# A change to a kernel

A Trainium2 kernel in raw Bass. Each change is traced through the code before it is run; then its result is given, and at the end why.

## The inputs

From the reference program:

~~~python
kernel_name = 'mk_cond_resid_d2_seqx_r4_0b37c4'
~~~

The reference program's inputs, by name, type and shape:

~~~text
x: float32 [8, 256, 256]
cond_1024: float32 [8, 256]
L0_cond_weight: float32 [256, 256]
L1_cond_Wxz: float32 [256, 256]
L1_cond_bxz: float32 [256]
L1_cond_Whz: float32 [256, 256]
L1_cond_bhz: float32 [256]
L1_cond_Wxr: float32 [256, 256]
L1_cond_bxr: float32 [256]
L1_cond_Whr: float32 [256, 256]
L1_cond_bhr: float32 [256]
L1_cond_Wxh: float32 [256, 256]
L1_cond_bxh: float32 [256]
L1_cond_Whh: float32 [256, 256]
L1_cond_bhh: float32 [256]
L1_cond_Whq: float32 [256, 256]
L1_cond_bhq: float32 [256]
~~~

## The kernel

This version passes the check below. Lines that stand in the diff are not repeated here, as marked.

~~~python
import concourse.bass as bass
from concourse import mybir
from contextlib import ExitStack
def modulated_linear_then_gru(
    nc: bass.Bass,
    x_cm: bass.AP,
    cond_cm: bass.AP,
    w_mod_cm: bass.AP,
    w_in_cm: bass.AP,
    w_rec_cm: bass.AP,
    w_out_cm: bass.AP,
    gate_bias: bass.AP,
    z_bias: bass.AP,
    out_bias: bass.AP,
    out: bass.AP,
):
    fp32 = mybir.dt.float32
    bf16 = mybir.dt.bfloat16
    ALU = mybir.AluOpType
    ACT = mybir.ActivationFunctionType
    P = 128
    KC = x_cm.shape[1]
    C = P * KC
    B = cond_cm.shape[2]
# ... lines 25 to 32 stand in the diff
    GC = T * B // GROUPS
    PARTS = 3
    Z_GROUPS = PARTS + 1
    R, Z, G = 0, 1, 2
    EPS = 1e-8
    SCALE = float(C) ** -0.5
    ctx = ExitStack()
    with ctx:
        def sb(name, shape, dt=fp32):
            return ctx.enter_context(nc.sbuf_tensor(name, shape, dt))
        def pb(name):
            return ctx.enter_context(nc.psum_tensor(name, [P, 512], fp32))
# ... lines 45 to 61 stand in the diff
        ys = sb("ys", [P, KC, B])
        ys_sq = sb("ys_sq", [P, KC, B])
        w_mod_sq = sb("w_mod_sq", [P, KC, C])
        d_sq = sb("d_sq", [P, KC, B])
        minus_half = sb("minus_half", [P, KC, B])
        d = sb("d", [P, KC, B])
        xs = sb("xs", [P, KC, T, B])
        lin = sb("lin", [P, KC, T, B])
        PART = 3 * B
        hidden = sb("hidden", [P, KC, SLOTS, PARTS * PART])
        r_hidden = sb("r_hidden", [P, KC, PARTS, B])
# ... lines 73 to 82 stand in the diff
        def h_word(k, slot, part=0):
            return hidden[:, k, slot, PART * part + 2:PART * (part + 1):3]
        def h_parts(k, slot, lo, hi):
            return hidden_bf[:, k, slot, 2 * PART * lo + 5:2 * PART * hi:6]
        def rh_parts(k, lo, hi):
            return r_hidden_bf[:, k, 2 * B * lo + 1:2 * B * hi:2]
        chunk_bank = [[pb(f"chunk_bank{p}{k}") for k in range(KC)] for p in range(2)]
        z_bank = pb("z_bank")
        z_rec_bank = pb("z_rec_bank")
        y_bank = pb("y_bank")
        r_bank = pb("r_bank")
        r_gate = [bank[:, KC * BC:KC * BC + B] for bank in (r_bank, z_bank)]
        lin_bank = [[r_bank, y_bank], chunk_bank[1]]
        def pre(parity, gate, m, lo, hi):
            if gate == Z:
                return z_bank[:, m * BC + lo * B:m * BC + hi * B]
            at = 0 if gate == R else BC
            return chunk_bank[parity][m][:, at + lo * B:at + hi * B]
        ld_cond, ld_wmod, ld_bias, ld_bq = sem("ld_cond"), sem("ld_wmod"), sem("ld_bias"), sem("ld_bq")
        ld_zbias = sem("ld_zbias")
        ld_x = [sem(f"ld_x{i}") for i in range(GROUPS)]
        ld_win, ld_wrec, ld_wout = sem("ld_win"), sem("ld_wrec"), sem("ld_wout")
        dve_step = sem("dve_step")
        ys_ready = sem("ys_ready")
        wsq_ready = sem("wsq_ready")
        dsq_ready = sem("dsq_ready")
        d_sq_ready = sem("d_sq_ready")
# ... lines 110 to 122 stand in the diff
        lin_ready = sem("lin_ready")
        x1_ready = sem("x1_ready")
        y_ready = sem("y_ready")
        res_ready = sem("res_ready")
        stored = [sem(f"stored{q}") for q in range(2)]
        pre_r = [sem(f"pre_r{k}") for k in range(KC)]
        z_seeded = sem("z_seeded")
        rec_z = sem("rec_z")
        pre_g = [sem(f"pre_g{k}") for k in range(KC)]
        r_ready = [sem(f"r_ready{k}") for k in range(KC)]
        g_ready = [sem(f"g_ready{k}") for k in range(KC)]
        rh_ready = [sem(f"rh_ready{k}") for k in range(KC)]
        rh_rest = [sem(f"rh_rest{k}") for k in range(KC)]
        rh_rest2 = [sem(f"rh_rest2{k}") for k in range(KC)]
        pre_z = sem("pre_z")
        h_ready = [sem(f"h_ready{k}") for k in range(KC)]
        h_rest = [sem(f"h_rest{k}") for k in range(KC)]
        h_rest2 = [sem(f"h_rest2{k}") for k in range(KC)]
        block = ctx.enter_context(nc.Block())
        @block.sync
        def _(sp):
            sp.dma_start(cond[:, :, :], cond_cm).then_inc(ld_cond, 16)
            for q in range(2):
                sp.sem_inc(stored[q], 16)
            for k in range(KC):
                sp.sem_inc(g_ready[k], 1)
            sp.dma_start(x[:, :, 0:GC], x_cm[:, :, 0:GC]).then_inc(ld_x[0], 16)
            sp.dma_start(w_rec[:, :, :, :], w_rec_cm).then_inc(ld_wrec, 16)
            for i in range(1, GROUPS):
                at = slice(i * GC, (i + 1) * GC)
                sp.dma_start(x[:, :, at], x_cm[:, :, at]).then_inc(ld_x[i], 16)
                if i == 1:
# ... lines 155 to 209 stand in the diff
            nc.scalar.activation(w_part[0][:, :, :, :], w_rec[:, :, :, :], ACT.Copy).then_inc(part_ready, 1)
            act.wait_ge(rest_ready, 1)
            nc.scalar.activation(w_part[1][:, :, :, :], w_rec_rest[:, :, :, :], ACT.Copy).then_inc(part_ready, 1)
            def seed_z(parity, j):
                nc.scalar.activation(
# ... lines 215 to 235 stand in the diff
            def own(ins):
                done[0] += 1
                ins.then_inc(dve_step, 1)
                dve.wait_ge(dve_step, done[0])
            def split_h(slot, t1):
                for k in range(KC):
                    dve.wait_ge(h_ready[k], t1)
                    nc.vector.tensor_tensor(h_word(k, slot, 1), h_word(k, slot), h_parts(k, slot, 0, 1), ALU.subtract
                                            ).then_inc(h_rest[k], 1)
                for k in range(KC):
                    dve.wait_ge(h_rest[k], t1)
                    nc.vector.tensor_tensor(h_word(k, slot, 2), h_word(k, slot, 1), h_parts(k, slot, 1, 2), ALU.subtract
                                            ).then_inc(h_rest2[k], 1)
                nc.vector.tensor_copy(hidden[:, :, slot, 4:4 + PART:3], h_word(every_chunk, slot))
            dve.wait_ge(ld_cond, 16)
            own(nc.vector.tensor_scalar(ys[:, :, :], cond[:, :, :], SCALE, None, ALU.mult))
            nc.vector.tensor_tensor(ys_sq[:, :, :], ys[:, :, :], ys[:, :, :], ALU.mult).then_inc(ys_ready, 1)
            dve.wait_ge(ld_wmod, 16)
            nc.vector.tensor_tensor(w_mod_sq[:, :, :], w_mod[:, :, :], w_mod[:, :, :], ALU.mult).then_inc(wsq_ready, 1)
            def scale_x(i):
                dve.wait_ge(ld_x[i], 16)
                steps = slice(i * T // GROUPS, (i + 1) * T // GROUPS)
                for k in range(KC):
                    mul = nc.vector.tensor_tensor(
                        xs[:, k, steps, :], x[:, k, i * GC:(i + 1) * GC].rearrange("p (t b) -> p t b", b=B),
                        ys[:, k, :].unsqueeze(1).to_broadcast([P, T // GROUPS, B]), ALU.mult)
                mul.then_inc(xs_ready, 1)
            def modulate(i):
                dve.wait_ge(linp_ready, i + 1)
                steps = slice(i * T // GROUPS, (i + 1) * T // GROUPS)
                for k in range(KC):
                    mul = nc.vector.tensor_tensor(
                        lin[:, k, steps, :], lin_bank[i % 2][k][:, :].rearrange("p (t b) -> p t b", b=B),
                        d[:, k, :].unsqueeze(1).to_broadcast([P, T // GROUPS, B]), ALU.mult)
                mul.then_inc(lin_ready, 1)
            def take_z(parity, m):
                nc.vector.tensor_scalar(z_in[:, parity, m, :, :].rearrange("p s b -> p (s b)"),
                                        z_bank[:, m * BC:(m + 1) * BC], bias_z[:, m:m + 1], None, ALU.add)
            scale_x(0)
            dve.wait_ge(dsq_ready, 1)
            nc.vector.tensor_scalar(d_sq[:, :, :], z_rec_bank[:, 0:KC * B].rearrange("p (k b) -> p k b", k=KC),
                                    EPS, None, ALU.add).then_inc(d_sq_ready, 1)
            for k in range(KC):
                nc.vector.tensor_copy(h_word(k, SLOTS - 1), cond[:, k, :]).then_inc(h_ready[k], 1)
# ... lines 280 to 286 stand in the diff
                                    ALU.subtract).then_inc(rest_ready, 1)
# ... lines 288 to 301 stand in the diff
            modulate(2)
            dve.wait_ge(ld_zbias, 16)
            own(nc.vector.tensor_tensor(bias_z[:, :], z_bx_bh[:, 0, :], z_bx_bh[:, 1, :], ALU.add))
            modulate(3)
            dve.wait_ge(in0_ready, 1)
            for m in range(KC):
                take_z(0, m)
            for m in range(KC):
                at = (m * Z_GROUPS + PARTS) * B
                seed = nc.vector.tensor_scalar(z_rec_bank[:, at:at + B], z_bank[:, m * BC:m * BC + B],
# ... lines 312 to 363 stand in the diff
                for k in range(KC):
                    mm = nc.tensor.matmul(cols, w[:, k, m * P:(m + 1) * P], moving(k),
                                          start=(first and k == 0), stop=True, skip_group_check=True)
                return mm
# ... lines 368 to 420 stand in the diff
                                        start=first, stop=True, skip_group_check=True)
            pe.wait_ge(ys_ready, 1)
            pe.wait_ge(wsq_ready, 1)
# ... lines 424 to 429 stand in the diff
                if i >= 2:
                    pe.wait_ge(lin_ready, i - 1)
                for m in range(KC):
                    mm = product(lin_bank[i % 2][m][:, :], w_mod, m,
                                 lambda k: xs[:, k, i * T // GROUPS:(i + 1) * T // GROUPS, :]
                                 .rearrange("p t b -> p (t b)"), True)
# ... lines 436 to 450 stand in the diff
            def gate_products(gate, t, p, j, parts, ready, bank1_read, rest, rest2, done):
                def products(m, k, w_parts, part):
                    for wp in range(w_parts):
                        mm = rec(pre(p, gate, m, j, j + 1), gate, m, k, wp, parts(k, part, part + 1))
                    return mm
                pe.wait_ge(ready[0], t + 1)
                products(0, 0, 3, 0)
                pe.wait_ge(bank1_read, t + 1)
                products(1, 0, 3, 0)
                pe.wait_ge(ready[1], t + 1)
                products(0, 1, 3, 0)
                products(1, 1, 3, 0)
                for k in range(KC):
                    pe.wait_ge(rest[k], t + 1)
                    products(0, k, 2, 1)
                pe.wait_ge(rest2[0], t + 1)
                products(0, 0, 1, 2)
                products(1, 0, 2, 1)
                pe.wait_ge(rest2[1], t + 1)
                products(0, 1, 1, 2).then_inc(done[0], 1)
# ... lines 471 to 500 stand in the diff
            mm.then_inc(y_ready, 1)
def kernel(**inputs):
    import numpy as np
    import concourse.bacc as bacc
    from concourse.bass_utils import run_bass_kernel_spmd
    def channel_major(a):
        return np.ascontiguousarray(np.asarray(a).T.reshape(-1, 128, a.shape[0]).transpose(1, 0, 2))
    x = np.asarray(inputs["x"])
    nb, nt, nch = x.shape
    w = {g: (inputs[f"L1_cond_Wx{g}"], inputs[f"L1_cond_Wh{g}"]) for g in "rzh"}
    gate_bias = np.zeros((96, 2, nch), x.dtype)
    for i, g in enumerate("rh"):
        for row in (0, 32, 64):
            gate_bias[row, i] = inputs[f"L1_cond_bx{g}"]
            gate_bias[row + 1, i] = inputs[f"L1_cond_bh{g}"]
    arrays = {
        "x_cm": channel_major(x.transpose(1, 0, 2).reshape(nt * nb, nch)),
        "cond_cm": channel_major(inputs["cond_1024"]),
        "w_mod_cm": channel_major(np.asarray(inputs["L0_cond_weight"]).T),
        "w_in_cm": np.ascontiguousarray(np.stack([channel_major(w[g][0]) for g in "rzh"], 1)),
        "w_rec_cm": np.ascontiguousarray(np.stack([channel_major(w[g][1]) for g in "rzh"], 1)),
        "w_out_cm": channel_major(inputs["L1_cond_Whq"]),
        "gate_bias": gate_bias,
        "z_bias": np.ascontiguousarray(np.stack(
            [inputs[f"L1_cond_b{a}z"].reshape(-1, 128).T for a in "xh"], 1)),
        "out_bias": np.ascontiguousarray(np.asarray(inputs["L1_cond_bhq"]).reshape(-1, 128).T),
    }
    nc = bacc.Bacc("TRN2", target_bir_lowering=False, num_devices=1)
    args = [nc.dram_tensor(k, a.shape, mybir.dt.from_np(a.dtype), kind="ExternalInput").ap() for k, a in arrays.items()]
    out = nc.dram_tensor("out_cm", (128, nch // 128, (nt + 16) * nb), mybir.dt.from_np(x.dtype), kind="ExternalOutput").ap()
    modulated_linear_then_gru(nc, *args, out)
    got = run_bass_kernel_spmd(nc, [arrays], core_ids=[0]).results[0]["out_cm"]
    return np.ascontiguousarray(got[:, :, 16 * nb:].reshape(128, nch // 128, nt, nb).transpose(3, 2, 1, 0).reshape(nb, nt, nch))
~~~

## The check

Each version is built for the chip and then run in the instruction-level simulator with its race detector on. The run must end, and the outputs must be finite and agree with the reference within bounds. A version can fail by a data race, a semaphore race, a deadlock, NaN or inf, wrong values, a read of memory that it has not written, or a refusal by the build. The simulator fills memory that was never written with NaN and refuses most reads of bytes that still belong to an earlier tile.

## Change 1, to the kernel above

~~~diff
--- before.py
+++ after.py
@@ -25,8 +25,6 @@
     T = x_cm.shape[2] // B
     BLOCK = 16
     BC = BLOCK * B
-    BODY = 4 * BLOCK
-    ITERS = T // BODY
     SLOTS = 2 * BLOCK
     NB = T // BLOCK
     GROUPS = 4
@@ -45,17 +43,18 @@
         def sem(name):
             return ctx.enter_context(nc.semaphore(name))
         x = sb("x", [P, KC, T * B])
-        x1, x1_rest, x1_rest2 = (sb(name, [P, KC, (1 + NB + 1) * BC]) for name in ("x1", "x1_rest", "x1_rest2"))
+        x1 = sb("x1", [P, KC, T * B])
         cond = sb("cond", [P, KC, B])
         w_mod = sb("w_mod", [P, KC, C])
-        w_in, w_in_rest, w_in_rest2 = (sb(name, [P, 3, KC, C]) for name in ("w_in", "w_in_rest", "w_in_rest2"))
-        w_out, w_out_rest, w_out_rest2 = (sb(name, [P, KC, C]) for name in ("w_out", "w_out_rest", "w_out_rest2"))
+        w_in = sb("w_in", [P, 3, KC, C])
+        w_out = sb("w_out", [P, KC, C])
         w_rec = sb("w_rec", [P, 3, KC, C])
         w_rec_rest = sb("w_rec_rest", [P, 3, KC, C])
         w_part = [sb(f"w_part{i}", [P, 3, KC, C], bf16) for i in range(PARTS)]
         bq = sb("bq", [P, KC])
-        bias_rows = sb("bias_rows", [96, 2, C])
-        ones = sb("ones", [96, BC], bf16)
+        bias_rows = sb("bias_rows", [2, 2, C])
+        ones = sb("ones", [2, 1])
+        gate_bias_cm = sb("gate_bias_cm", [P, 2, KC])
         z_bx_bh = sb("z_bx_bh", [P, 2, KC])
         bias_z = sb("bias_z", [P, KC])
         z_in = sb("z_in", [P, 2, KC, BLOCK, B])
@@ -73,10 +72,6 @@
         z_pre = sb("z_pre", [P, KC, B])
         scan_mul = sb("scan_mul", [P, KC, PART])
         result = sb("result", [P, 2, KC, BC])
-        def high(words):
-            return words.bitcast(bf16).rearrange(
-                {2: "p (c two) -> p c two", 3: "p k (c two) -> p k c two",
-                 4: "p g k (c two) -> p g k c two"}[len(words.shape)], two=2)[..., 1]
         hidden_bf = hidden[:, :, :, :].bitcast(bf16)
         r_hidden_bf = r_hidden[:, :, :, :].rearrange("p k g b -> p k (g b)").bitcast(bf16)
         every_chunk = slice(0, KC)
@@ -110,13 +105,10 @@
         exponent_ready = sem("exponent_ready")
         d_ready = sem("d_ready")
         bias_ready = sem("bias_ready")
+        bias_summed = sem("bias_summed")
         in0_ready = sem("in0_ready")
         part_ready = sem("part_ready")
         rest_ready = sem("rest_ready")
-        bulk_rest = sem("bulk_rest")
-        bulk_parts = sem("bulk_parts")
-        x1_own = sem("x1_own")
-        x1_parts = sem("x1_parts")
         z_ready = sem("z_ready")
         xs_ready = sem("xs_ready")
         linp_ready = sem("linp_ready")
@@ -155,55 +147,29 @@
                     sp.dma_start(w_out[:, :, :], w_out_cm).then_inc(ld_wout, 16)
                 if i == 2:
                     sp.dma_start(w_in[:, :, :, :], w_in_cm).then_inc(ld_win, 16)
-            def store(n, parity):
+            for n in range(NB):
                 sp.wait_ge(res_ready, (n + 1) * KC)
-                sp.dma_start(out[:, :, bass.ds(n * BC, BC)], result[:, 1 - parity, :, :]
-                             ).then_inc(stored[1 - parity], 16)
-            for it in range(ITERS):
-                for b in range(BODY // BLOCK):
-                    store(it * (BODY // BLOCK) + b, b % 2)
-            store(NB, 0)
-            sp.wait_ge(stored[0], 16 + 16 * (NB // 2))
-            sp.wait_ge(stored[1], 16 + 16 * (NB // 2 + 1))
+                sp.dma_start(out[:, :, (n + 1) * BC:(n + 2) * BC], result[:, n % 2, :, :]).then_inc(stored[n % 2], 16)
+            for q in range(2):
+                sp.wait_ge(stored[q], 16 + 16 * (NB // 2))
         @block.gpsimd
         def _(pool):
             nc.gpsimd.memset(minus_half[:, :, :], -0.5).then_inc(exponent_ready, 1)
-            nc.gpsimd.memset(x1[:, :, 0:BC], 0.0)
-            nc.gpsimd.memset(hidden[:, :, BLOCK:SLOTS - 1, 2::3], 0.0)
-            nc.gpsimd.memset(x1[:, :, (1 + NB) * BC:], 0.0).then_inc(x1_ready, 1)
             pool.wait_ge(exponent_ready, 1)
             pool.wait_ge(d_sq_ready, 1)
             nc.gpsimd.tensor_tensor(d[:, :, :], d_sq[:, :, :], minus_half[:, :, :], ALU.pow).then_inc(d_ready, 1)
-            def split_weight(w, rest, rest2, nth):
-                nc.gpsimd.tensor_tensor(rest[...], w[...], high(w[...]), ALU.subtract).then_inc(bulk_rest, 1)
-                pool.wait_ge(bulk_rest, nth)
-                nc.gpsimd.tensor_tensor(rest2[...], rest[...], high(rest[...]), ALU.subtract).then_inc(bulk_parts, 1)
             for i in range(GROUPS):
                 pool.wait_ge(lin_ready, i + 1)
                 for k in range(KC):
                     add = nc.gpsimd.tensor_tensor(
-                        x1[:, k, BC + i * GC:BC + (i + 1) * GC],
+                        x1[:, k, i * GC:(i + 1) * GC],
                         lin[:, k, :, :].rearrange("p t b -> p (t b)")[:, i * GC:(i + 1) * GC],
                         x[:, k, i * GC:(i + 1) * GC], ALU.add)
                 add.then_inc(x1_ready, 1)
-                if i == 0:
-                    pool.wait_ge(ld_wout, 16)
-                    split_weight(w_out, w_out_rest, w_out_rest2, 1)
-                if i == 2:
-                    pool.wait_ge(ld_win, 16)
-                    split_weight(w_in, w_in_rest, w_in_rest2, 2)
-            pool.wait_ge(x1_ready, 1 + GROUPS)
-            for n in range(NB):
-                cols = bass.ds((n + 2) * BC, BC)
-                nc.gpsimd.tensor_tensor(x1_rest[:, :, cols], x1[:, :, cols], high(x1[:, :, :])[:, :, cols],
-                                        ALU.subtract).then_inc(x1_own, 1)
-                pool.wait_ge(x1_own, n + 1)
-                nc.gpsimd.tensor_tensor(x1_rest2[:, :, cols], x1_rest[:, :, cols], high(x1_rest[:, :, :])[:, :, cols],
-                                        ALU.subtract).then_inc(x1_parts, 1)
         @block.scalar
         def _(act):
             act.dma_start(w_mod[:, :, :], w_mod_cm).then_inc(ld_wmod, 16)
-            act.dma_start(bias_rows[:, :, :], gate_bias).then_inc(ld_bias, 16)
+            act.dma_start(bias_rows[:, :, :], gate_bias[0:2, :, :]).then_inc(ld_bias, 16)
             act.dma_start(z_bx_bh[:, :, :], z_bias).then_inc(ld_zbias, 16)
             act.dma_start(bq[:, :], out_bias).then_inc(ld_bq, 16)
             act.wait_ge(ld_wrec, 16)
@@ -215,21 +181,21 @@
                     z_rec_bank[:, 0:KC * Z_GROUPS * B].rearrange("p (m g b) -> p m g b", m=KC, g=Z_GROUPS)[:, :, PARTS, :],
                     z_in[:, parity, :, j, :], ACT.Copy).then_inc(z_seeded, 1)
             act.wait_ge(z_seeded, 1)
-            for it in range(ITERS):
-                for s in range(BODY):
-                    t = it * BODY + s
-                    p, j = s // BLOCK % 2, s % BLOCK
-                    for k in range(KC):
-                        act.wait_ge(pre_r[k], t + 1)
-                        nc.scalar.activation(r_gate[k], pre(p, R, k, j, j + 1),
-                                             ACT.Sigmoid).then_inc(r_ready[k], 1)
-                    act.wait_ge(pre_z, t + 1)
-                    nc.scalar.activation(scan_mul[:, :, 2::3], z_pre[:, :, :], ACT.Sigmoid, scale=-1.0)
-                    for k in range(KC):
-                        act.wait_ge(pre_g[k], t + 1)
-                        nc.scalar.activation(hidden[:, k, (s - 1) % SLOTS, 3:3 + PART:3], pre(p, G, k, j, j + 1),
-                                             ACT.Tanh).then_inc(g_ready[k], 1)
-                    seed_z((s + 1) // BLOCK % 2, (s + 1) % BLOCK)
+            act.wait_ge(bias_ready, 2)
+            for t in range(T):
+                p, j = t // BLOCK % 2, t % BLOCK
+                for k in range(KC):
+                    act.wait_ge(pre_r[k], t + 1)
+                    nc.scalar.activation(r_gate[k], pre(p, R, k, j, j + 1), ACT.Sigmoid,
+                                         bias=gate_bias_cm[:, 0, k:k + 1]).then_inc(r_ready[k], 1)
+                act.wait_ge(pre_z, t + 1)
+                nc.scalar.activation(scan_mul[:, :, 2::3], z_pre[:, :, :], ACT.Sigmoid, scale=-1.0)
+                for k in range(KC):
+                    act.wait_ge(pre_g[k], t + 1)
+                    nc.scalar.activation(hidden[:, k, (t - 1) % SLOTS, 3:3 + PART:3], pre(p, G, k, j, j + 1), ACT.Tanh,
+                                         bias=gate_bias_cm[:, 1, k:k + 1]).then_inc(g_ready[k], 1)
+                if t + 1 < T:
+                    seed_z((t + 1) // BLOCK % 2, (t + 1) % BLOCK)
         @block.vector
         def _(dve):
             done = [0]
@@ -280,7 +246,7 @@
             split_h(SLOTS - 1, 1)
             nc.vector.memset(scan_mul[:, :, 0::3], 0.0)
             nc.vector.memset(scan_mul[:, :, 1::3], -1.0)
-            nc.vector.memset(ones[:, :], 1.0)
+            nc.vector.memset(ones[:, :], 1.0).then_inc(bias_ready, 1)
             scale_x(1)
             dve.wait_ge(part_ready, 1)
             nc.vector.tensor_tensor(w_rec_rest[:, :, :, :], w_rec[:, :, :, :], w_part[0][:, :, :, :],
@@ -288,14 +254,11 @@
             dve.wait_ge(d_ready, 1)
             modulate(0)
             scale_x(2)
-            dve.wait_ge(ld_bias, 16)
-            for group in (64, 32):
-                rows = bias_rows[group:group + 32, :, :]
-                own(nc.vector.tensor_tensor(rows, rows, high(rows), ALU.subtract))
             modulate(1)
             scale_x(3)
-            rows = bias_rows[64:96, :, :]
-            nc.vector.tensor_tensor(rows, rows, high(rows), ALU.subtract).then_inc(bias_ready, 1)
+            dve.wait_ge(bias_summed, 1)
+            nc.vector.tensor_copy(gate_bias_cm[:, :, :], z_rec_bank[:, KC * B:KC * B + 2 * KC]
+                                  .rearrange("p (g k) -> p g k", g=2)).then_inc(bias_ready, 1)
             dve.wait_ge(part_ready, 2)
             nc.vector.tensor_tensor(w_part[2][:, :, :, :], w_rec_rest[:, :, :, :], w_part[1][:, :, :, :],
                                     ALU.subtract).then_inc(rest_ready, 1)
@@ -312,52 +275,47 @@
                                                bias_z[:, m:m + 1], None, ALU.add)
             seed.then_inc(z_seeded, 1)
             dve.wait_ge(ld_bq, 16)
-            def finish(n, parity, k, slot_free):
+            def finish(n, k):
                 if k == 0:
-                    dve.wait_ge(stored[1 - parity], slot_free)
+                    dve.wait_ge(y_ready, n + 1)
+                    dve.wait_ge(stored[n % 2], 16 + 16 * (n // 2))
                 nc.vector.scalar_tensor_tensor(
-                    out=result[:, 1 - parity, k, :], in0=y_bank[:, k * BC:(k + 1) * BC], scalar=bq[:, k:k + 1],
-                    in1=x1[:, k, bass.ds(n * BC, BC)], op0=ALU.add, op1=ALU.add).then_inc(res_ready, 1)
-            for it in range(ITERS):
-                for s in range(BODY):
-                    t = it * BODY + s
-                    p, j = s // BLOCK % 2, s % BLOCK
-                    n = it * (BODY // BLOCK) + s // BLOCK
-                    before = (s - 1) % SLOTS
-                    for k in range(KC):
-                        dve.wait_ge(r_ready[k], t + 1)
-                        nc.vector.tensor_tensor(r_hidden[:, k, 0, :], r_gate[k], h_word(k, before),
-                                                ALU.mult).then_inc(rh_ready[k], 1)
-                    for k in range(KC):
-                        dve.wait_ge(rh_ready[k], t + 1)
-                        nc.vector.tensor_tensor(r_hidden[:, k, 1, :], r_hidden[:, k, 0, :], rh_parts(k, 0, 1),
-                                                ALU.subtract).then_inc(rh_rest[k], 1)
-                    for k in range(KC):
-                        dve.wait_ge(rh_rest[k], t + 1)
-                        nc.vector.tensor_tensor(r_hidden[:, k, 2, :], r_hidden[:, k, 1, :], rh_parts(k, 1, 2),
-                                                ALU.subtract).then_inc(rh_rest2[k], 1)
-                    dve.wait_ge(rec_z, t + 1)
-                    nc.vector.tensor_reduce(
-                        z_pre[:, :, :], z_rec_bank[:, 0:KC * Z_GROUPS * B].rearrange(
-                            "p (m g b) -> p m b g", m=KC, g=Z_GROUPS),
-                        axis=mybir.AxisListType.X, op=ALU.add).then_inc(pre_z, 1)
-                    if j in (4, 5):
-                        if j == 4:
-                            dve.wait_ge(y_ready, n + 1)
-                        finish(n, p, j - 4, it * (16 * BODY // SLOTS) + 16 * (s // SLOTS) + 16)
-                    if j in (10, 11):
-                        if j == 10:
-                            dve.wait_ge(z_ready, n + 1)
-                        take_z(1 - p, j - 10)
-                    for k in range(KC):
-                        dve.wait_ge(g_ready[k], t + 2)
-                        nc.vector.tensor_tensor_scan(hidden[:, k, s % SLOTS, 0:PART], scan_mul[:, k, :],
-                                                     hidden[:, k, before, 2:2 + PART], 0.0, ALU.mult, ALU.add
-                                                     ).then_inc(h_ready[k], 1)
-                    split_h(s % SLOTS, t + 2)
-            dve.wait_ge(y_ready, NB + 1)
+                    out=result[:, n % 2, k, :], in0=y_bank[:, k * BC:(k + 1) * BC], scalar=bq[:, k:k + 1],
+                    in1=x1[:, k, n * BC:(n + 1) * BC], op0=ALU.add, op1=ALU.add).then_inc(res_ready, 1)
+            for t in range(T):
+                p, j, n = t // BLOCK % 2, t % BLOCK, t // BLOCK
+                before = (t - 1) % SLOTS
+                for k in range(KC):
+                    dve.wait_ge(r_ready[k], t + 1)
+                    nc.vector.tensor_tensor(r_hidden[:, k, 0, :], r_gate[k], h_word(k, before),
+                                            ALU.mult).then_inc(rh_ready[k], 1)
+                for k in range(KC):
+                    dve.wait_ge(rh_ready[k], t + 1)
+                    nc.vector.tensor_tensor(r_hidden[:, k, 1, :], r_hidden[:, k, 0, :], rh_parts(k, 0, 1),
+                                            ALU.subtract).then_inc(rh_rest[k], 1)
+                for k in range(KC):
+                    dve.wait_ge(rh_rest[k], t + 1)
+                    nc.vector.tensor_tensor(r_hidden[:, k, 2, :], r_hidden[:, k, 1, :], rh_parts(k, 1, 2),
+                                            ALU.subtract).then_inc(rh_rest2[k], 1)
+                dve.wait_ge(rec_z, t + 1)
+                nc.vector.tensor_reduce(
+                    z_pre[:, :, :], z_rec_bank[:, 0:KC * Z_GROUPS * B].rearrange(
+                        "p (m g b) -> p m b g", m=KC, g=Z_GROUPS),
+                    axis=mybir.AxisListType.X, op=ALU.add).then_inc(pre_z, 1)
+                if n > 0 and j in (4, 5):
+                    finish(n - 1, j - 4)
+                if n + 1 < NB and j in (8, 9):
+                    if j == 8:
+                        dve.wait_ge(z_ready, n + 1)
+                    take_z(1 - p, j - 8)
+                for k in range(KC):
+                    dve.wait_ge(g_ready[k], t + 2)
+                    nc.vector.tensor_tensor_scan(hidden[:, k, t % SLOTS, 0:PART], scan_mul[:, k, :],
+                                                 hidden[:, k, before, 2:2 + PART], 0.0, ALU.mult, ALU.add
+                                                 ).then_inc(h_ready[k], 1)
+                split_h(t % SLOTS, t + 2)
             for k in range(KC):
-                finish(NB, 0, k, 16 + 16 * (NB // 2))
+                finish(NB - 1, k)
         @block.tensor
         def _(pe):
             def product(cols, w, m, moving, first):
@@ -368,53 +326,25 @@
             def in_tile(n, parity, gate, m, k):
                 first = k == 0 and (gate == R or (gate == Z and m == 0))
                 return nc.tensor.matmul(pre(parity, gate, m, 0, BLOCK), w_in[:, gate, k, m * P:(m + 1) * P],
-                                        x1[:, k, bass.ds((n + 1) * BC, BC)],
+                                        x1[:, k, n * BC:(n + 1) * BC],
                                         start=first, stop=True, skip_group_check=True)
             def out_tile(parity, m, k):
                 return nc.tensor.matmul(y_bank[:, m * BC:(m + 1) * BC], w_out[:, k, m * P:(m + 1) * P],
                                         h_word(k, slice(parity * BLOCK, (parity + 1) * BLOCK)),
                                         start=(m == 0 and k == 0), stop=True, skip_group_check=True)
-            PRODUCTS = ((0, 0), (1, 0), (2, 0), (0, 1), (1, 1), (0, 2))
-            W_IN = [high(w[:, :, :, :]) for w in (w_in, w_in_rest, w_in_rest2)]
-            X1 = [high(x[:, :, :]) for x in (x1, x1_rest, x1_rest2)]
-            W_OUT = [high(w[:, :, :]) for w in (w_out, w_out_rest, w_out_rest2)]
-            def in_bias(parity, gate, m, steps):
-                return nc.tensor.matmul(pre(parity, gate, m, steps.start, steps.stop),
-                                        high(bias_rows[:, :, :])[:, gate // 2, m * P:(m + 1) * P],
-                                        ones[:, 0:(steps.stop - steps.start) * B], start=False, stop=True,
-                                        skip_group_check=True)
-            def bulk_tiles(what, gate):
-                return [(what, gate, m, k, i) for m in range(KC) for k in range(KC) for i in range(len(PRODUCTS))]
-            outs, z_tiles, others = bulk_tiles("out", None), bulk_tiles("in", Z), bulk_tiles("in", R) + bulk_tiles("in", G)
-            BULK = []
-            for j in range(BLOCK):
-                for i in range(6):
-                    BULK.append((outs or (i > 0 and z_tiles) or others).pop(0))
-            HALVES = (slice(0, BLOCK // 2), slice(BLOCK // 2, BLOCK))
-            BIAS_AT = dict(zip(range(BLOCK - 8, BLOCK), [(gate, m, half) for m in range(KC) for gate in (R, G)
-                                                         for half in HALVES]))
-            def bulk(at, n, p):
-                what, gate, m, k, i = BULK[at]
-                wp, part = PRODUCTS[i]
-                cols = slice(m * P, (m + 1) * P)
-                first = k == 0 and i == 0
-                last = k == KC - 1 and m == KC - 1 and i == 5
-                if what == "out":
-                    if at == 0:
-                        pe.wait_ge(bulk_parts, 1)
-                    mm = nc.tensor.matmul(y_bank[:, m * BC:(m + 1) * BC], W_OUT[wp][:, k, cols],
-                                          h_parts(k, slice((1 - p) * BLOCK, (2 - p) * BLOCK), part, part + 1),
-                                          start=(first and m == 0), stop=True, skip_group_check=True)
-                    if last:
-                        mm.then_inc(y_ready, 1)
-                else:
-                    if gate == R and first and m == 0:
-                        pe.wait_ge(x1_parts, n + 1)
-                    mm = nc.tensor.matmul(pre(1 - p, gate, m, 0, BLOCK), W_IN[wp][:, gate, k, cols],
-                                          X1[part][:, k, bass.ds((n + 2) * BC, BC)],
-                                          start=first and (gate == R or (gate == Z and m == 0)),
-                                          stop=True, skip_group_check=True)
-                    if gate == Z and last:
+            def bulk(n, j):
+                p = n % 2
+                m, k = j % 4 // KC, j % KC
+                if j < 4:
+                    if n > 0:
+                        mm = out_tile(1 - p, m, k)
+                        if j == 3:
+                            mm.then_inc(y_ready, 1)
+                elif n + 1 < NB:
+                    if j == 4:
+                        pe.wait_ge(x1_ready, 1 + (n + 1) * GROUPS // NB)
+                    mm = in_tile(n + 1, 1 - p, (Z, R, G)[j // 4 - 1], m, k)
+                    if j == 7:
                         mm.then_inc(z_ready, 1)
             def rec(cols, gate, m, k, wp, moving, first=False):
                 return nc.tensor.matmul(cols, w_part[wp][:, gate, k, m * P:(m + 1) * P], moving,
@@ -424,6 +354,14 @@
             for m in range(KC):
                 mm = product(z_rec_bank[:, m * B:(m + 1) * B], w_mod_sq, m, lambda k: ys_sq[:, k, :], m == 0)
             mm.then_inc(dsq_ready, 1)
+            pe.wait_ge(ld_bias, 16)
+            pe.wait_ge(bias_ready, 1)
+            for gate in range(2):
+                for k in range(KC):
+                    at = KC * B + gate * KC + k
+                    mm = nc.tensor.matmul(z_rec_bank[:, at:at + 1], bias_rows[:, gate, k * P:(k + 1) * P], ones[:, :],
+                                          start=False, stop=True, skip_group_check=True)
+            mm.then_inc(bias_summed, 1)
             pe.wait_ge(ld_wmod, 16)
             for i in range(GROUPS):
                 pe.wait_ge(xs_ready, i + 1)
@@ -436,15 +374,11 @@
                 mm.then_inc(linp_ready, 1)
             pe.wait_ge(ld_win, 16)
             pe.wait_ge(lin_ready, 3)
-            pe.wait_ge(x1_ready, 2)
+            pe.wait_ge(x1_ready, 1)
             for gate in (Z, R, G):
-                if gate == R:
-                    pe.wait_ge(bias_ready, 1)
                 for m in range(KC):
                     for k in range(KC):
                         mm = in_tile(0, 0, gate, m, k)
-                    if gate != Z:
-                        in_bias(0, gate, m, slice(0, BLOCK))
                 if gate == Z:
                     mm.then_inc(in0_ready, 1)
             pe.wait_ge(rest_ready, 2)
@@ -471,30 +405,23 @@
                 products(1, 1, 2, 1)
                 products(1, 0, 1, 2)
                 products(1, 1, 1, 2).then_inc(done[1], 1)
-            for it in range(ITERS):
-                for s in range(BODY):
-                    t = it * BODY + s
-                    p, j = s // BLOCK % 2, s % BLOCK
-                    n = it * (BODY // BLOCK) + s // BLOCK
-                    before = (s - 1) % SLOTS
-                    gate_products(R, t, p, j, lambda k, lo, hi: h_parts(k, before, lo, hi),
-                                  h_ready, g_ready[1], h_rest, h_rest2, pre_r)
-                    pe.wait_ge(z_seeded, t + 1)
-                    for m in range(KC):
-                        for k in range(KC):
-                            for wp in range(PARTS):
-                                mm = rec(z_rec_bank[:, m * Z_GROUPS * B:(m * Z_GROUPS + PARTS) * B], Z, m, k, wp,
-                                         h_parts(k, before, 0, PARTS), m == 0 and k == 0 and wp == 0)
-                    mm.then_inc(rec_z, 1)
-                    bulk(6 * j, n, p)
-                    if j in BIAS_AT:
-                        in_bias(1 - p, *BIAS_AT[j])
-                    gate_products(G, t, p, j, rh_parts, rh_ready, r_ready[1], rh_rest, rh_rest2, pre_g)
-                    for i in range(1, 6):
-                        bulk(6 * j + i, n, p)
+            for t in range(T):
+                p, j, n = t // BLOCK % 2, t % BLOCK, t // BLOCK
+                before = (t - 1) % SLOTS
+                gate_products(R, t, p, j, lambda k, lo, hi: h_parts(k, before, lo, hi),
+                              h_ready, g_ready[1], h_rest, h_rest2, pre_r)
+                pe.wait_ge(z_seeded, t + 1)
+                for m in range(KC):
+                    for k in range(KC):
+                        for wp in range(PARTS):
+                            mm = rec(z_rec_bank[:, m * Z_GROUPS * B:(m * Z_GROUPS + PARTS) * B], Z, m, k, wp,
+                                     h_parts(k, before, 0, PARTS), m == 0 and k == 0 and wp == 0)
+                mm.then_inc(rec_z, 1)
+                gate_products(G, t, p, j, rh_parts, rh_ready, r_ready[1], rh_rest, rh_rest2, pre_g)
+                bulk(n, j)
             for k in range(KC):
                 pe.wait_ge(h_ready[k], T + 1)
-            pe.wait_ge(res_ready, KC * NB)
+            pe.wait_ge(res_ready, KC * (NB - 1))
             for m in range(KC):
                 for k in range(KC):
                     mm = out_tile(1, m, k)
~~~

### Trace

1. The diff, in order.
- Constants: `BODY` and `ITERS` go.
- Buffers: `x1` shrinks to `[P, KC, T * B]`. The rest copies of `x1`, `w_in` and `w_out` go. `bias_rows` becomes `[2, 2, C]`, `ones` becomes fp32 `[2, 1]`, and `gate_bias_cm` is new. `high` goes.
- Semaphores: `bias_summed` is new. `bulk_rest`, `bulk_parts`, `x1_own` and `x1_parts` go.
- sync: stores run n = 0..NB-1 to out columns `(n + 1) * BC`, with result slot n % 2.
- gpsimd: the memsets of `x1` and `hidden` go, and so do all splits, along with `pool.wait_ge(ld_wout, 16)` and `pool.wait_ge(ld_win, 16)`.
- scalar: a two-row bias DMA, a wait for `bias_ready` 2, and biased Sigmoid and Tanh.
- vector: `ones` memset increments `bias_ready`, the bias copy comes from `z_rec_bank`, and `finish` and `take_z` are renumbered.
- tensor: bias matmuls into `z_rec_bank`, plain fp32 `in_tile` and `out_tile` in `bulk`, one bulk call at the end of each step, and a final wait of `KC * (NB - 1)`.

2. Are the bias sums right? `for row in (0, 32, 64)` puts bx in row 0 and bh in row 1, and the DMA takes `gate_bias[0:2, :, :]`. The lhsT is `[2, 128]` and the rhs `[2, 1]`, both fp32, so column `KC*B + gate*KC + k` receives bx + bh for chunk k. With KC = 2 those are columns 2B to 2B+3. The m = 0 product into `z_rec_bank` had start=True, which clears the bits of the bank. The bias columns were untouched since, so start=False overwrites there, as the Trainium skill's PSUM page states. The values hold.

3. Can these matmuls collide with the VectorE read of `z_rec_bank` for `d_sq`? PE waits for `bias_ready` 1, from the `ones` memset, which follows that read on the strict-FIFO VectorE queue. The copy waits for `bias_summed` 1 and increments `bias_ready` to 2. ScalarE waits for 2. The later seed into the bank follows the copy on VectorE, and PE's recurrent z products wait for `z_seeded`. No cycle appears: the memset comes before every VectorE wait that depends on the later linear products. Closed.

4. Does the single `bulk(n, j)` collide in `z_bank`, where `r_gate[1]` lives? It follows G's `gate_products`, which waits for `rh_ready[1]`, so VectorE has read `r_gate[1]` and ScalarE has written it. ScalarE's next write needs `pre_r[1]` of step t+1, issued by PE after the bulk matmul; the matmuls complete in program order. Z tiles fall at j = 4..7, and `z_ready` rises at j = 7. `take_z` waits n + 1 at j = 8 and reads again at j = 9. Its reads precede `h_ready` of their step, so the next r write is ordered after them. Closed by `dve.wait_ge(z_ready, n + 1)` and `pe.wait_ge(ready[1], t + 1)`.

5. The chunk banks: at n = 0, j = 8..11 write R into parity 1 and j = 12..15 write G. R with k = 0 starts each m bank; G has start=False on cleared bits and overwrites. Block 1 then reads parity 1. At a middle block the old readers of 1-p ended at the previous block's j = 15. In the last block, `n + 1 < NB` is false and nothing is written.

6. Counts for y. At n = 0 there is no out tile. At n = 1, j = 3, `y_ready` becomes 1 and `finish(0, ·)` waits for 1 at j = 4. At n = NB-1 it becomes NB-1, and the last finishes bring `res_ready` to 2(NB-1), the value of PE's final wait. The tail makes `y_ready` NB, which `finish(NB - 1, k)` awaits. `stored` starts at 16: n = 0 and 1 wait for 16, n = 2 waits for 32 after store 0. At the end each slot holds 16 + 16·(NB/2), matching the SP wait.

7. Who orders `x1`? `add.then_inc(x1_ready, 1)` gives i + 1 for group i. PE waits for 1 before block 0, then `1 + (n + 1) * GROUPS // NB`, which for the last block is 1 + 3 = 4. VectorE reaches `x1` through PE's `y_ready`. The removed zero padding is no longer indexed, and the zeroed `hidden` slots 16..30 were for an out tile at n = 0 that no longer runs. The first BC columns of `out` are now unwritten, but `got[:, :, 16 * nb:]` drops them.

8. Who orders the weights now read directly? `w_in` is read by `in_tile` after `pe.wait_ge(ld_win, 16)`. That closes for `w_in`. `w_part` has `pe.wait_ge(rest_ready, 2)` for part 2, as before.

9. For `w_out`, the writer is `sp.dma_start(w_out[:, :, :], w_out_cm).then_inc(ld_wout, 16)`. The former reader was gpsimd's `split_weight`, behind `pool.wait_ge(ld_wout, 16)`; PE read only the split copies, behind `bulk_parts`. Now `out_tile` reads `w_out[:, k, m * P:(m + 1) * P]` on PE. First read: n = 1, j = 0, t = 16. PE's waits up to there are `ys_ready`, `wsq_ready`, `ld_bias`, `bias_ready`, `ld_wmod`, `xs_ready`, `lin_ready`, `ld_win`, `x1_ready`, `rest_ready`, the step waits and `z_seeded`. None is `ld_wout`. The printed code plus the hunks covers every PE line, and the tail adds only `h_ready` and `res_ready`.

10. Does another engine carry the order to PE? VectorE waits for cond, w_mod, x groups, z bias and bq loads. ScalarE waits for `ld_wrec`, gpsimd for none of the loads any more, and SP never waits for `ld_wout`. The `w_in` DMA is issued later on the same SP queue and PE awaits it. The Trainium skill's DMA page says completion is not FIFO per issuing engine and that one DMA's semaphore says nothing about an earlier DMA's other engines. Its semaphore therefore does not order the `w_out` write before PE's read. The suspicion stands.

11. Weighing: banks, counts and bias arithmetic close. The open access is PE's read of `w_out` against its SBUF load, with nothing between them on any schedule. In time the load probably lands long before t = 16, so values would likely be right, and the race detector is what should object. The forecast is a data race on `w_out`, first met at `out_tile` in block 1.

Verdict before the run: it fails with a data race (chance of passing: 7 in 100).

### Result

The version passed the check. It also gave the right result on a Trainium2 chip.

## Why change 1 passed

A near version failed with a data race:

~~~text
RaceCondition: Single-core race (core 0)
READ(x1) without proper synchronization with prior op WRITE(x1) which is Pool instruction #12, but this READ is only synchronized with Pool instructions through #11.
Prior Instruction I-111 :  PL TensorTensor wait:S[lin_ready]>=3 out=[dt.float32@x1_set+1024:[[4096, 128], [1, 512]]] in=[dt.float32@lin_set+1024:[[4096, 128], [1, 512]], dt.float32@x_set+1024:[[4096, 128], [1, 512]]] op=AluOpType.add 
[cut]
~~~

From that version to this one:

~~~diff
--- before.py
+++ after.py
@@ -342,4 +342,6 @@
                             mm.then_inc(y_ready, 1)
                 elif n + 1 < NB:
+                    if j == 4:
+                        pe.wait_ge(x1_ready, 1 + (n + 1) * GROUPS // NB)
                     mm = in_tile(n + 1, 1 - p, (Z, R, G)[j // 4 - 1], m, k)
                     if j == 7:
@@ -373,5 +375,5 @@
             pe.wait_ge(ld_win, 16)
             pe.wait_ge(lin_ready, 3)
-            pe.wait_ge(x1_ready, 2)
+            pe.wait_ge(x1_ready, 1)
             for gate in (Z, R, G):
                 for m in range(KC):
~~~

The easiest place to break was PE's read of `x1`. Gpsimd writes it in four groups, and each `add.then_inc(x1_ready, 1)` raises the count by 1, so group i is complete at i + 1. The leading gpsimd memset that used to add one is gone. PE therefore takes group 0 at `pe.wait_ge(x1_ready, 1)`, and each later block at `pe.wait_ge(x1_ready, 1 + (n + 1) * GROUPS // NB)`, placed before its first `in_tile`.

The near version had one wait, for 2, covering groups 0 and 1. Its message names a Pool add behind `S[lin_ready]>=3`, writing 512 elements at offset 1024 in a row of 4096. That is group 2, chunk 0. The message does not name the reader; it is likely PE's `in_tile` matmul, since both hunks change only PE's waits. The two hunks add the per-block wait and lower the first.

`w_out` is also ordered, though no `ld_wout` wait remains. Its DMA and the later `w_in` DMA are both issued from SP with 128 partitions outermost, so each runs on all 16 engines. The Trainium skill's DMA page says each engine's semaphore increment lands only after every earlier write from that engine. `pe.wait_ge(ld_win, 16)` therefore covers `w_out`. The pass agrees with this, but no message shows how the detector orders the pair.

The trace in hindsight. Step 10 went wrong. It used the DMA page's warning that completion is "not FIFO per issuing engine" and concluded that the `w_in` semaphore "does not order the `w_out` write before PE's read". The page's example is a later DMA on one engine after an earlier one on 16. The step never counted the engines. Both SBUF tensors start with `P` = 128, and the DRAM sides come from `channel_major`, also with 128 first, so k = 16 for both. The same passage makes the increment strongly ordered behind earlier writes of its engine. With `w_out` issued at i == 1, `w_in` at i == 2 and a wait for the full 16, every engine's `w_out` data has landed.

Step 9's search was correct: no `ld_wout` wait remains. It proved only that no direct wait exists. The step's remark that PE formerly "read only the split copies" was false: the unchanged tail already read `w_out` through `out_tile(1, m, k)`, after `bulk_parts` had carried gpsimd's `ld_wout` wait to PE. Step 11's "with nothing between them on any schedule" is false for the same reason as step 10's conclusion: `pe.wait_ge(ld_win, 16)` stands between them. Step 7 closed the `x1` risk correctly.

To carry over. When a DMA's own wait disappears, look for a full wait on a later DMA of the same queue and count the engines of both: by the DMA page's strong-ordering rule, it covers the earlier data only on engines that the later DMA also uses. When a producer's leading increment is removed, recount every threshold per block.
